# A change to a kernel

A Trainium2 kernel in raw Bass. Each change is traced through the code before it is run; then its result is given, and at the end why.

## The inputs

From the reference program:

~~~python
kernel_name = 'mk_adaln_d2_jaxref_r4_631f07'
~~~

The reference program's inputs, by name, type and shape:

~~~text
L0_attn_X: float32 [2, 2048, 256]
L0_attn_W_q: float32 [512, 256]
L0_attn_W_k: float32 [512, 256]
L0_attn_W_v: float32 [512, 256]
L0_attn_W_o: float32 [256, 512]
L0_attn_lambda_q1: float32 [16, 16]
L0_attn_lambda_k1: float32 [16, 16]
L0_attn_lambda_q2: float32 [16, 16]
L0_attn_lambda_k2: float32 [16, 16]
L0_attn_rms_scale: float32 [32]
L0_ffn_wg: float32 [256, 8]
L0_ffn_w1: float32 [8, 256, 512]
L0_ffn_w3: float32 [8, 256, 512]
L0_ffn_w2: float32 [8, 512, 256]
L0_c: float32 [2, 256]
L0_wmod: float32 [256, 1536]
L1_attn_wq: float32 [256, 256]
L1_attn_bq: float32 [256]
L1_attn_wk: float32 [256, 256]
L1_attn_bk: float32 [256]
L1_attn_wv: float32 [256, 256]
L1_attn_bv: float32 [256]
L1_attn_wo: float32 [256, 256]
L1_attn_bo: float32 [256]
L1_ffn_wg: float32 [256, 8]
L1_ffn_w1: float32 [8, 256, 1024]
L1_ffn_w2: float32 [8, 1024, 256]
L1_c: float32 [2, 256]
L1_wmod: float32 [256, 1536]
~~~

## The kernel

This version passes the check below. Parts that the changes do not touch are left out, as marked.

~~~python
from contextlib import ExitStack
import concourse.bass as bass
from concourse import mybir
F32 = mybir.dt.float32
BF16 = mybir.dt.bfloat16
I32 = mybir.dt.int32
ALU = mybir.AluOpType
ACT = mybir.ActivationFunctionType
AX = mybir.AxisListType
ds = bass.ds
P = 128
B, N, D = 2, 2048, 256
S = B * N
T = S // P
DC = D // P
GROUP = 512
GT = GROUP // P
NG = N // GROUP
H = 16
DV = 32
DH = 16
DQ = H * DV
NE = 8
CAP0, CAP1 = 1024, 512
# ... lines 25 to 32 left out
                      ("iota", P), ("part", 1), ("headof", NE), ("blockdiag", NE * 17), ("tile_of", T * NE),
# ... lines 34 to 63 left out
def wait_apart(engine, sem, value, passed):
    engine.wait_ge(sem, value)
    engine.sem_inc(passed, 1)
class Counted:
    def __init__(self, engine, sem, base=0):
        self.engine, self.sem, self.base, self.n = engine, sem, base, 0
    def then(self, instruction):
        self.n += 1
        instruction.then_inc(self.sem, 1)
        self.engine.wait_ge(self.sem, self.base + self.n)
# ... lines 74 to 77 left out
class Core:
    def __init__(self, nc, ctx):
        self.nc, self.ctx = nc, ctx
        sb = self.sb
# ... lines 82 to 86 left out
        self.rows = sb("rows", [P, 2, B, 4, D], F32)
        self.passed = ctx.enter_context(nc.semaphore("passed"))
    def sb(self, name, shape, dtype):
        return self.ctx.enter_context(self.nc.sbuf_tensor(name, shape, dtype))
    def c(self, name):
        a, b = CONSTS[name]
        return self.consts[:, a:b]
GATE_A, SHIFT_B, SCALE_B, GATE_B = range(4)
class stage(ExitStack):
# ... lines 96 to 98 left out
    def sb(self, n, shape, dtype):
        return self.enter_context(self.nc.sbuf_tensor(f"{self.name}_{n}", shape, dtype))
    def ps(self, n, shape, dtype=F32):
        return self.enter_context(self.nc.psum_tensor(f"{self.name}_{n}", shape, dtype))
    def sem(self, n):
        self.sems.append(self.enter_context(self.nc.semaphore(f"{self.name}_{n}")))
        return self.sems[-1]
# ... lines 106 to 111 left out
            def _(pool):
                for sem in self.sems:
                    pool.sem_clear(sem)
# ... lines 115 to 128 left out
        block = s.engines()
        units = [(layer, b, half) for layer in range(2) for b in range(B) for half in range(2)]
        @block.sync
        def _(sp):
            for layer in range(2):
                sp.dma_start(c[:, layer], cT[layer].rearrange("(k p) b -> p k b", p=P)).then_inc(small_in, 16)
            sp.dma_start(core.consts[:], consts).then_inc(small_in, 16)
            for layer in range(2):
                sp.dma_start(w[:, layer], wmod[layer].rearrange("(k p) n -> p k n", p=P)).then_inc(w_in, 16)
            sp.dma_start(core.x[:], X.rearrange("b (t p) d -> p (b t) d", p=P)).then_inc(x_in, 16)
            for n in range(3):
                sp.dma_start(w_first[:, n], wT[n].rearrange("(k p) n -> p k n", p=P)).then_inc(x_in, 16)
            sp.wait_ge(x_in, 64)
        @block.scalar
        def _(act):
            act.wait_ge(small_in, 48)
            act.activation(e[:], c[:], ACT.Exp, scale=-1.0).then_inc(c_exp, 1)
# ... lines 146 to 198 left out
        last = dve.bn_stats(stats[:, j], core.x[:, ds(g * GT + j, 1), :])
    chain.then_apart(last, core.passed)
    for j in range(GT):
        last = dve.bn_aggr(mv[:, j], stats[:, j])
# ... lines 203 to 211 left out
        last = dve.tensor_scalar(normed[:, j:j + 1, :], core.x[:, ds(g * GT + j, 1), :], mv[:, j, 0:1],
                                 rstd[:, j:j + 1], ALU.subtract, ALU.mult)
# ... lines 214 to 217 left out
        last = (b + 1) * NG - 1
# ... lines 219 to 224 left out
def project0(nc, core, w, qk_parts, v_rows):
    with stage(nc, "project0") as s:
# ... lines 227 to 231 left out
        SLOTS = 4
# ... lines 233 to 236 left out
        RING = 6
# ... lines 238 to 245 left out
        stored = [s.sem(f"stored{i}") for i in range(SLOTS)]
        v_stored = s.sem("v_stored")
        block = s.engines()
# ... lines 249 to 298 left out
        def _(pool):
            pool.sem_inc(parts_ok, SLOTS)
            def step(b, g, next_b, after):
                for o in range(QK):
                    pool.wait_ge(mid_ok, g * QK + o + 1)
                    pool.tensor_tensor(parts[:, o % SLOTS, 2], rest[:, o % SLOTS], parts[:, o % SLOTS, 1],
                                       ALU.subtract).then_inc(parts_ok, 1)
            run_flat(step)
# ... lines 307 to 390 left out
PAIR = 2
# ... lines 392 to 396 left out
STACKS = 3
class Head:
    def __init__(self, i, n):
        self.n, self.at, self.round = STACKS * i + n, n % STACKS, i + n // STACKS
def attention0(nc, core, qk_parts, v_rows, oT, sums, first, lambdas, rms_scale, woT):
    with stage(nc, "attention0") as s:
        RING_P, RING_S, RING_M, RING_O, RING_R = 8, 3, 3, 2, 4
# ... lines 404 to 419 left out
        loaded = [s.sem(f"loaded{i}") for i in range(STACKS)]
        stored = [s.sem(f"stored{i}") for i in range(RING_R)]
        block = s.engines()
        N_STEPS, N_MAX = len(STEPS), len(MAXIMA) + 1
        LOADS = len(RUNS[0]) + len(RUNS[1]) + 1
        PAIRS = N_STEPS // PAIR
# ... lines 426 to 448 left out
        def run(engine, step):
            def heads(i, n, rest):
                step(*(Head(i, n + ahead) if ahead < rest else None for ahead in range(3)))
            rounds = (HEADS - 2) // STACKS - 1
            step(None, Head(0, 0), Head(0, 1))
            heads(0, 0, 3)
            with engine.Fori(0, rounds) as i:
                for n in range(1, 1 + STACKS):
                    heads(i, n, 3)
            for n in range(1 + STACKS * rounds, HEADS):
                heads(0, n, HEADS - n)
        @block.sync
        def _(sp):
            def load(to):
                nx = to.n if isinstance(to.n, int) else sp.snap(to.n)
                for which, stack in ((0, qs[to.at]), (1, ks[to.at])):
                    for strip, part, count in RUNS[which]:
                        sp.dma_start(stack[strip * DH:(strip + count) * DH].rearrange("p a t -> p (a t)"),
                                     qk_parts[part:part + count, which, ds(nx, 1)].rearrange(
                                         "s n (d a) t -> s (n d) (a t)", a=2)).then_inc(loaded[to.at], 16)
                sp.dma_start(vh[to.at][:], v_rows[:, ds(nx, 1)].rearrange("(k p) n e -> p k (n e)", p=P))\
                    .then_inc(loaded[to.at], 16)
# ... lines 471 to 507 left out
            def store(head, turn):
                tile, slot = TURNS[turn - 1], (turn - 1) % RING_R
                h = head - 1 if turn == 0 else head
                h = h if isinstance(h, int) else sp.snap(h)
                wait_apart(sp, taken, head * Q_TILES + turn + RING_O, core.passed)
                for half in range(2):
                    rows = slice(half * 2 * DV, (half + 1) * 2 * DV)
                    sp.dma_start(oT[ds(h, 1), :, tile * GROUP:(tile + 1) * GROUP].rearrange(
                        "n e (u v t) -> v (n e) u t", v=2, t=P)[half], results[rows, slot, 0]).then_inc(stored[slot], 16)
                    sp.dma_start(sums[ds(h, 1), :, tile * GROUP:(tile + 1) * GROUP].rearrange(
                        "n e (u v t) -> v (n e) u t", v=2, t=P)[half],
                        results[half * 2 * DV:(half + 1) * 2 * DV:DV, slot, 1]).then_inc(stored[slot], 16)
# ... lines 520 to 527 left out
        def _(pool):
            def step(head, after, later):
                if head is not None:
                    for k in range(1, N_STEPS, 2):
                        pool.wait_ge(values_ok, head.n * N_STEPS + k + 1)
                        to, lo = (k - 1) % RING_P, left(k)
                        pool.tensor_tensor(probs[:, to, :, lo:], probs[:, to, :, lo:], probs[:, k % RING_P, :, lo:],
                                           ALU.add).then_inc(pair_ok, 1)
            run(pool, step)
# ... lines 537 to 601 left out
            def step(at_head, next_head, later):
                if at_head is None:
                    maxima(next_head.n, range(len(MAXIMA)))
                    return
                for k in range(N_STEPS):
                    whose, items = maxima_at(at_head.n, k, next_head, later)
                    if whose is not None:
                        maxima(whose.n, items)
# ... lines 610 to 748 left out
def out0_gates0(nc, core, first, oT, sums, wg, h_rows, scores):
    with stage(nc, "out0") as s:
        RING_H, RING_T = 3, 4
# ... lines 752 to 781 left out
        loaded = [s.sem(f"loaded{i}") for i in range(RING_H)]
        stored = [s.sem(f"stored{i}") for i in range(RING_T)]
        block = s.engines()
        h_view = h_rows.rearrange("(t p) c -> p t c", p=P)
        GROUPS = T // GT
# ... lines 787 to 789 left out
        def _(sp):
            def load(g):
                at = g % RING_H
                if g >= RING_H:
                    sp.wait_ge(turned_h, (g - RING_H + 1) * GT)
                    sp.wait_ge(turned_l, g - RING_H + 1)
                b, start = g // NG, g % NG * GROUP
                sp.dma_start(total[at][:], out_totals(sums, b, start)).then_inc(loaded[at], 16)
                sp.dma_start(heads[at][:], out_heads(oT, b, start)).then_inc(loaded[at], 16)
            def store(t):
                sp.wait_ge(h_ok, t + 1)
                sp.dma_start(h_view[:, t, 0:D], h[t % RING_T][:]).then_inc(stored[t % RING_T], 16)
# ... lines 802 to 992 left out
def gates(nc, core, layer, wg, h_rows, scores):
    with stage(nc, f"gates{layer}") as s:
# ... lines 995 to 1008 left out
        stored = [s.sem(f"stored{i}") for i in range(2)]
        block = s.engines()
        h_view = h_rows.rearrange("(t p) c -> p t c", p=P)
        LINKS = NORM_LINKS + 1
        def run(engine, step):
            for b in range(B):
                with engine.Fori(0, NG // 2) as i:
                    for at in range(2):
                        step(b, i * 2 + (b * NG + at), at)
# ... lines 1018 to 1023 left out
            def step(b, g, at):
                tile = sp.snap(g * GT)
                wait_apart(sp, h_ok, g + 2, core.passed)
                sp.dma_start(h_view[:, ds(tile, GT), 0:D], h[at][:]).then_inc(stored[at], 16)
# ... lines 1028 to 1109 left out
    for half in range(2):
        last = pe.matmul(ps_totals[:, half], flat[:, half * P:(half + 1) * P], core.c("ones"), start=True, stop=True)
# ... lines 1112 to 1115 left out
    for half in range(2):
        last = pe.matmul(out, totals[:, half], core.c("tile_before")[:, half * T * NE:(half + 1) * T * NE],
                         start=False, stop=half == 1)
    last.then_inc(sums_ok, 1)
def listing0(nc, core, place, slots):
    chunks = CAP0 // P
    with stage(nc, "list0") as s:
# ... lines 1123 to 1125 left out
        iota = s.sb("iota", [P, P], BF16)
        high = s.sb("high", [P, T, NE], F32)
        hot = s.sb("hot", [P, T * NE, chunks], F32)
        marks = s.sb("marks", [P, T, NE, 2, chunks], BF16)
        hot_low = [s.sb(f"hot_low{i}", [P, NE, P], BF16) for i in range(2)]
        zeros = s.sb("zeros", [P, P], BF16)
        tokens = s.sb("tokens", [P, NE, chunks], F32)
        ps = s.ps("ps_list", [P, NE, 2, chunks])
        steps, marks_ok, zero_ok, low_ok, low_used, done = (s.sem(n) for n in (
            "steps", "marks_ok", "zero_ok", "low_ok", "low_used", "done"))
        block = s.engines()
# ... lines 1137 to 1140 left out
            dve.tensor_copy(iota[:], core.c("iota"))
# ... lines 1142 to 1151 left out
            dve.tensor_scalar(flat[:, :, 0], hot[:], core.c("part"), None, ALU.mult)
# ... lines 1153 to 1187 left out
        add = s.sb("add", [P, NE], I32)
# ... lines 1189 to 1204 left out
        block = s.engines()
# ... lines 1206 to 1247 left out
        def _(pe):
            for i in range(ROUNDS):
                pe.wait_ge(count_ok, i + 1)
                pe.matmul(ps_3[:].rearrange("p n e -> p (n e)"), core.c("ones"),
                          counts[:].rearrange("p n e -> p (n e)"), start=True, stop=True).then_inc(total_ok, 1)
            pe.wait_ge(mask_ok, ROUNDS + 1)
            pe.matmul(ps_c[:], core.c("ones"), count[:], start=True, stop=True).then_inc(total_ok, 1)
            prefix(pe, core, equal, ps_totals, totals_ok, totals, (copied, 1), ps_rank, sums_ok)
            pe.wait_ge(mask_ok, ROUNDS + 2)
            prefix(pe, core, above, ps_totals, totals_ok, totals, (copied, 2), ps_place, sums_ok)
class Unit:
    def __init__(self, pair, n, per):
        if isinstance(pair, int):
            pair, n = pair + n // (2 * per), n % (2 * per)
        self.pair = pair + 1 if n >= 2 * per else pair
        self.u = pair * (2 * per) + n
        self.e = pair * 2 + n // per
        self.part, self.at = n % per, n // per % 2
def unit_steps(engine, per, step, ahead=1):
# ... lines 1267 to 1273 left out
def experts0(nc, core, h_rows, slots, w1, w3, w2, added):
    CH = CAP0 // P
    UC = GT
    MC = HID0 // P
    UNITS = 2 * NE
    with stage(nc, "experts0") as s:
        w_up = [[s.sb(f"w{n}_{i}", [P, DC, HID0], F32) for i in range(2)] for n in (1, 3)]
        w_down = [s.sb(f"w2_{i}", [P, MC, D], F32) for i in range(2)]
        index = [s.sb(f"index{i}", [P, CH], I32) for i in range(2)]
        rows = [s.sb(f"gathered{i}", [P, UC, D + NE], F32) for i in range(2)]
# ... lines 1284 to 1289 left out
        zeros = s.sb("zeros", [P, 4, D], F32)
# ... lines 1291 to 1299 left out
        gathered = [s.sem(f"gathered{i}") for i in range(2)]
        block = s.engines()
        @block.sync
        def _(sp):
            def load(e, at):
                for to, w in ((w_up[0], w1), (w_up[1], w3), (w_down, w2)):
                    sp.dma_start(to[at][:], w[ds(e, 1)].rearrange("e (k p) n -> p (e k) n", p=P)).then_inc(
                        w_in[at], 16)
# ... lines 1308 to 1319 left out
        def _(pool):
            pool.sem_inc(out_free, 2)
            def step(now, after):
                if after is not None:
# ... lines 1324 to 1326 left out
                    wait_apart(pool, scaled_ok, after.u + 1, core.passed)
                    for c in range(UC):
                        col = after.part * UC + c
                        pool.indirect_dma_start(
                            rows[after.part][:, c], None, h_rows,
                            bass.IndirectOffsetOnAxis(ap=index[after.at][:, col:col + 1], axis=0))\
                            .then_inc(gathered[after.part], 16)
                    if now is None and after.u == 1:
                        pool.wait_ge(zero_out, 16 * T // 4)
                if now is not None:
                    wait_apart(pool, out_ok, (now.u + 2) * 2, core.passed)
                    for c in range(UC):
                        col = now.part * UC + c
                        pool.indirect_dma_start(
                            added, bass.IndirectOffsetOnAxis(ap=index[now.at][:, col:col + 1], axis=0),
                            out[now.part][:, c], None, compute_op=ALU.add).then_inc(scattered, 16)
                    pool.wait_ge(scattered, (now.u + 1) * UC * 16)
                    pool.sem_inc(out_free, 1)
            unit_steps(pool, 2, step, ahead=2)
        @block.scalar
        def _(act):
            act.sem_inc(out_ok, 2)
            def step(now, after):
                if now is not None:
                    for m in range(MC):
                        act.wait_ge(up_ok, now.u * MC + m + 1)
                        act.activation(silu[:, m % 2], ps_a[m % 2][:], ACT.Silu).then_inc(silu_ok, 1)
                if after is not None:
                    act.wait_ge(turned, after.u + 2)
                    act.activation(xT[after.part][:], ps_t[:], ACT.Copy).then_inc(xT_ok, 1)
                if now is not None:
                    act.wait_ge(out_free, now.u + 1)
                    for n in range(2):
                        act.wait_ge(down_ok, now.u * 2 + n + 1)
                        act.activation(out[now.part][:, 2 * n:2 * n + 2], ps_y[n][:], ACT.Copy).then_inc(out_ok, 1)
            unit_steps(act, 2, step)
        @block.vector
        def _(dve):
            dve.memset(zeros[:], 0.0).then_inc(zero_ok, 1)
            dve.sem_inc(scaled_ok, 2)
            dve.sem_inc(hid_ok, 2)
            def step(now, after):
                if after is not None:
                    dve.wait_ge(gathered[after.part], (after.e + 1) * UC * 16)
                    dve.tensor_copy(score[after.part][:], rows[after.part][:, :, ds(after.e + D, 1)]).then_inc(score_ok, 1)
                    dve.wait_ge(score_ok, after.u + 1)
                    dve.wait_ge(turned, after.u + 1)
# ... lines 1374 to 1378 left out
                if now is not None:
                    for m in range(MC):
                        dve.wait_ge(silu_ok, now.u * MC + m + 1)
                        dve.tensor_tensor(hT[:, m], ps_b[m % 2][:], silu[:, m % 2], ALU.mult).then_inc(hid_ok, 1)
            unit_steps(dve, 2, step)
        @block.tensor
        def _(pe):
            pe.sem_inc(turned, 1)
            def step(now, after):
                if now is not None:
                    pe.wait_ge(xT_ok, now.u + 1)
                    if now.part == 0:
                        wait_apart(pe, w_in[now.at], now.pair * 48 + 48, core.passed)
                    for m in range(MC):
                        pe.wait_ge(hid_ok, now.u * MC + m + 1)
# ... lines 1394 to 1397 left out
                        last.then_inc(up_ok, 1)
                if after is not None:
# ... lines 1400 to 1404 left out
                    last.then_inc(turned, 1)
                if now is not None:
                    pe.wait_ge(hid_ok, (now.u + 1) * MC + 2)
                    for n in range(2):
                        pe.wait_ge(out_ok, now.u * 2 + n + 1)
# ... lines 1410 to 1413 left out
                        last.then_inc(down_ok, 1)
            unit_steps(pe, 2, step)
def project1(nc, core, added, wq, wk, wv, bq, bk, bv, qT, kT, v):
    with stage(nc, "project1") as s:
# ... lines 1418 to 1435 left out
        (w_in, gated_ok, x_ok, stats_ok, mean_ok, var_ok, std_ok, rstd_ok, normed_ok, turned,
         hT_ok, out_ok, exp_ok, high_ok, sum_ok, v_ok) = (s.sem(n) for n in names)
        extra_in = [s.sem(f"extra_in{i}") for i in range(2)]
        block = s.engines()
        @block.sync
        def _(sp):
            def load(g):
                if g >= 2:
                    sp.wait_ge(x_ok, g - 1)
                sp.dma_start(extra[g % 2][:], added.rearrange("(t p) d -> p t d", p=P)[:, g * GT:(g + 1) * GT])\
                    .then_inc(extra_in[g % 2], 16)
# ... lines 1447 to 1456 left out
        def _(pool):
            for g in range(B * NG):
                pool.wait_ge(extra_in[g % 2], (g // 2 + 1) * 16)
                pool.tensor_tensor(extra[g % 2][:], extra[g % 2][:], core.rows[:, 0, g // NG, GATE_B:GATE_B + 1]
                                   .broadcast_to([P, GT, D]), ALU.mult).then_inc(gated_ok, 1)
                pool.wait_ge(gated_ok, g + 1)
                pool.tensor_tensor(core.x[:, g * GT:(g + 1) * GT], core.x[:, g * GT:(g + 1) * GT], extra[g % 2][:],
                                   ALU.add).then_inc(x_ok, 1)
        @block.scalar
        def _(act):
# ... lines 1467 to 1469 left out
            def modulate(b, g):
                act.wait_ge(turned, g + 1)
                if g >= 2:
                    act.wait_ge(out_ok, (g - 1) * OUTS)
# ... lines 1474 to 1476 left out
            def step(b, g, next_b, after):
                if after is not None:
                    root(after)
                for o in range(QK):
                    act.wait_ge(out_ok, g * OUTS + o + 1)
                    if g > 0:
                        act.wait_ge(sum_ok, (g - 1) * QK + o + 1)
                    column = bias[:, o // DC, o % DC:o % DC + 1]
                    act.activation(exps[:, o], ps_o[o][:], ACT.Exp, bias=column).then_inc(exp_ok, 1)
                    act.activation(high[:, o], ps_o[o][:], ACT.Relu, bias=column).then_inc(high_ok, 1)
                if after is not None:
                    modulate(next_b, after)
# ... lines 1489 to 1493 left out
        def _(dve):
            def statistics(g):
                dve.wait_ge(x_ok, g + 1)
# ... lines 1497 to 1504 left out
            def normalise(g):
# ... lines 1506 to 1508 left out
                if g > 0:
                    dve.wait_ge(turned, g)
# ... lines 1511 to 1514 left out
            def step(b, g, next_b, after):
# ... lines 1516 to 1525 left out
                for n in range(VO):
                    dve.wait_ge(out_ok, g * OUTS + QK + n + 1)
# ... lines 1528 to 1536 left out
        def _(pe):
            def turn(g):
# ... lines 1539 to 1545 left out
                last.then_inc(turned, 1)
            def step(b, g, next_b, after):
                pe.wait_ge(hT_ok, (g + 1) * DC)
                for o in range(QK):
# ... lines 1550 to 1554 left out
                    last.then_inc(out_ok, 1)
                if after is not None:
                    turn(after)
                for n in range(VO):
# ... lines 1559 to 1565 left out
                    last.then_inc(out_ok, 1)
# ... lines 1567 to 1569 left out
def linear1(nc, core, wo, bo, qT, kT, v):
# ... lines 1571 to 1573 left out
    with stage(nc, "linear1") as s:
# ... lines 1575 to 1578 left out
        PAIR = 2
        ROWS = PAIR * DH
# ... lines 1581 to 1590 left out
        zeros = s.sb("zeros", [P, 2 * NE * 32], BF16)
# ... lines 1592 to 1600 left out
        (w_in, ready, k_copied, v_copied, q_ok, a_ok, masked_ok, k_turned, k_ok, out_ok, outT_ok, state_in, state_ok, turned,
         den_ok, o_ok, o_turned, oT_ok, y_ok, y_sum, y_done, x_ok) = (s.sem(n) for n in names)
        block = s.engines()
        def run(engine, first, step):
            for b in range(B):
# ... lines 1606 to 1611 left out
                with engine.Fori(0, CHUNKS // 2 - 2) as i:
# ... lines 1613 to 1618 left out
        def _(sp):
            sp.dma_start(w[:], wo.rearrange("(k p) n -> p k n", p=P)).then_inc(w_in, 16)
            sp.dma_start(bias[:], bo.partition_broadcast(P)).then_inc(w_in, 16)
            sp.wait_ge(w_in, 32)
        @block.gpsimd
        def _(pool):
            pool.sem_inc(x_ok, 1)
            pool.wait_ge(ready, 1)
            def step(b, old, now, new, newer, at):
                if newer is not None:
                    wait_apart(pool, k_turned, newer + 1, core.passed)
                    pool.tensor_copy(kc[at][:], kT[:, :, ds(newer * P, P)]).then_inc(k_copied, 1)
                if new is not None:
                    wait_apart(pool, state_in, new + 1, core.passed)
                    pool.tensor_copy(vp[1 - at][:, :, 0:DH].rearrange("p (a h) e -> p a h e", a=1),
                                     v[:, ds(new, 1), :].rearrange("p a (h e) -> p a h e", h=H)).then_inc(v_copied, 1)
                if old is not None:
                    wait_apart(pool, y_done, old + 1, core.passed)
                    pool.tensor_tensor(core.x[:, ds(old, 1), :], core.x[:, ds(old, 1), :],
                                       y[:].unsqueeze(1), ALU.add).then_inc(x_ok, 1)
            run(pool, lambda b: None, step)
        @block.scalar
        def _(act):
            def step(b, old, now, new, newer, at):
                if newer is not None:
                    act.wait_ge(a_ok, newer + 1)
                    for n, heads in enumerate(("first_heads", "second_heads")):
                        act.activation(q_one[at][:, :, n], qT[:, :, ds(newer * P, P)], ACT.Identity,
# ... lines 1647 to 1651 left out
                if now is not None:
                    act.wait_ge(turned, now + 1)
                    act.wait_ge(out_ok, now + 1)
# ... lines 1655 to 1659 left out
            run(act, lambda b: None, step)
        @block.vector
        def _(dve):
# ... lines 1663 to 1665 left out
            dve.memset(zeros[:], 0.0).then_inc(ready, 1)
            dve.sem_inc(masked_ok, 2)
            dve.wait_ge(w_in, 32)
            def first(b):
                if b > 0:
                    dve.wait_ge(out_ok, b * CHUNKS)
                dve.memset(state[:], 0.0).then_inc(state_ok, 1)
            def step(b, old, now, new, newer, at):
                if new is not None:
                    dve.wait_ge(a_ok, new + 3)
                    for half in range(2):
                        tiles = slice(half * TILES // 2, (half + 1) * TILES // 2)
# ... lines 1678 to 1685 left out
                if old is not None:
                    dve.wait_ge(y_ok, old + 2)
                    dve.wait_ge(x_ok, old + 1)
                    dve.tensor_tensor(y[:], ps_x[:, 1], bias[:], ALU.add).then_inc(y_sum, 1)
                    dve.wait_ge(y_sum, old + 1)
                    dve.tensor_tensor(y[:], y[:], core.rows[:, 1, b, GATE_A], ALU.mult).then_inc(y_done, 1)
                if now is not None:
                    dve.wait_ge(turned, now + 2)
# ... lines 1694 to 1699 left out
            run(dve, first, step)
        @block.tensor
        def _(pe):
            pe.sem_inc(state_in, 2)
            pe.sem_inc(turned, 1)
            pe.sem_inc(y_ok, 1)
            pe.sem_inc(a_ok, 2)
            pe.sem_inc(k_turned, 2)
            pe.wait_ge(ready, 1)
            pe.wait_ge(w_in, 32)
            def first(b):
                pe.wait_ge(state_ok, b * CHUNKS + b + 1)
                pe.matmul(ps_s[:].rearrange("p g h e -> p (g h e)"), core.ident_bf[:], zeros[:], start=True,
                          stop=False, skip_group_check=True)
            def step(b, old, now, new, newer, at):
                if new is not None:
# ... lines 1716 to 1718 left out
                    for hg in range(HG):
                        for r in range(TILES):
                            rows = slice(r * ROWS, (r + 1) * ROWS)
                            last = pe.matmul(ps_a[:, r, hg].rearrange("p n t -> p (n t)"), kc[1 - at][rows, hg],
                                             q_one[1 - at][rows, hg].rearrange("p n t -> p (n t)"), start=True,
                                             stop=True, tile_position=(r * ROWS, 0))
                    last.then_inc(a_ok, 1)
                if now is not None:
                    pe.wait_ge(state_ok, now + (b + 1))
                    for g4 in range(G4):
                        hg, half = g4 // 2, g4 % 2
                        pe.matmul(ps_out[:, g4:g4 + 1], state[:, hg, 4 * half:4 * half + 4].rearrange("p h e -> p (h e)"),
                                  qT[:, hg:hg + 1, ds(now * P, P)], start=(g4 == 0), stop=False, skip_group_check=True)
# ... lines 1732 to 1737 left out
                if now is not None:
# ... lines 1739 to 1746 left out
                    last.then_inc(out_ok, 1)
# ... lines 1748 to 1758 left out
                if now is not None:
# ... lines 1760 to 1763 left out
                    last.then_inc(turned, 1)
# ... lines 1765 to 1770 left out
            run(pe, first, step)
def route1(nc, core, scores, source, weight):
    with stage(nc, "route1") as s:
# ... lines 1774 to 1780 left out
        steps, mask_ok, sums_ok, totals_ok, copied = (s.sem(n) for n in (
            "steps", "mask_ok", "sums_ok", "totals_ok", "copied"))
        block = s.engines()
# ... lines 1784 to 1787 left out
        def _(dve):
            link = Counted(dve, steps).then
# ... lines 1790 to 1794 left out
            dve.tensor_tensor(mask[:], wide, experts, ALU.is_equal).then_inc(mask_ok, 1)
            copy_totals(dve, (totals_ok, 1), ps_totals, totals, copied)
            dve.wait_ge(sums_ok, 1)
            link(dve.tensor_scalar(other[:], ps_place[:], float(CAP1), None, ALU.is_lt))
            link(dve.tensor_tensor(mask[:], mask[:], other[:], ALU.mult))
            link(dve.tensor_tensor(other[:], mask[:], scores[:], ALU.mult))
            link(dve.tensor_reduce(weight[:], other[:], AX.X, ALU.add))
            link(dve.tensor_tensor(other[:], ps_place[:], bases, ALU.add))
            link(dve.tensor_scalar(other[:], other[:], float(-S), None, ALU.add))
            link(dve.tensor_tensor(other[:], other[:], mask[:], ALU.mult))
            link(dve.tensor_reduce(row[:], other[:], AX.X, ALU.add))
            link(dve.tensor_scalar(source[:], row[:], float(S), None, ALU.add))
        @block.tensor
# ... lines 1808 to 1814 stand in the diff
        low_i = s.sb("low_i", [P, T], I32)
        high_i = s.sb("high_i", [P, T], I32)
        low = s.sb("low", [P, T], BF16)
# ... lines 1818 to 1827 stand in the diff
        def _(dve):
            chain = Counted(dve, steps)
            dve.tensor_single_scalar(low_i[:], source[:], P - 1, ALU.bitwise_and)
            dve.tensor_single_scalar(high_i[:], source[:], 7, ALU.arith_shift_right)
            chain.then(dve.tensor_copy(iota[:], core.c("iota")))
            dve.tensor_copy(low[:], low_i[:])
            chain.then(dve.tensor_copy(high[:], high_i[:]))
            chain.then(dve.tensor_tensor(hot[:], high[:].unsqueeze(2).broadcast_to([P, T, COLS]),
# ... lines 1836 to 1841 stand in the diff
            for n in range(T // PART):
                part = slice(n * PART, (n + 1) * PART)
                dve.tensor_tensor(hot_low[:, part], low[:, part].unsqueeze(2).broadcast_to([P, PART, P]),
# ... lines 1845 to 1851 stand in the diff
            for t in range(T):
                if t % PART == 0:
                    pe.wait_ge(low_ok, t // PART + 1)
# ... lines 1855 to 1861 stand in the diff
    with stage(nc, "experts1") as s:
        w_up = [s.sb(f"w1_{i}", [P, DC, HID1], F32) for i in range(2)]
        w_down = [s.sb(f"w2_{i}", [P, MC, D], F32) for i in range(2)]
        index = [s.sb(f"index{i}", [P, CH], I32) for i in range(2)]
        rows = [s.sb(f"gathered{i}", [P, CH, D], F32) for i in range(2)]
# ... lines 1867 to 1883 stand in the diff
            def load(e, at):
                for to, w in ((w_up, w1), (w_down, w2)):
                    sp.dma_start(to[at][:], w[ds(e, 1)].rearrange("e (k p) n -> p (e k) n", p=P)).then_inc(
# ... lines 1887 to 1914 stand in the diff
                    pool.tensor_copy(index[after.at][:], slots[:, ds(after.e * CH, CH)]).then_inc(index_ok, 1)
                    wait_apart(pool, index_ok, after.e + 1, core.passed)
                    for c in range(CH):
                        pool.indirect_dma_start(
# ... lines 1919 to 1924 stand in the diff
            act.sem_inc(out_ok, 2)
            def step(now, after):
                if now is not None:
                    for m in range(0, MC, 2):
                        act.wait_ge(up_ok, now.u * MC + m + 1)
                        act.activation(hT[:, m], ps_a[m % RING][:], ACT.Relu).then_inc(hid_ok, 1)
                if after is not None:
# ... lines 1932 to 1944 stand in the diff
                        dve.wait_ge(up_ok, now.u * MC + m + 1)
                        dve.tensor_scalar(hT[:, m], ps_a[m % RING][:], 0.0, None, ALU.max).then_inc(relu_ok, 1)
            unit_steps(dve, 1, step)
        @block.tensor
        def _(pe):
            pe.sem_inc(turned, 2)
            def step(now, after):
                if now is not None:
                    pe.wait_ge(xT_ok, now.u + 1)
                    wait_apart(pe, w_in[now.at], now.pair * 32 + 32, core.passed)
                    for m in range(MC):
                        if m >= RING:
                            pe.wait_ge((hid_ok, relu_ok)[m % 2], now.u * (MC // 2) + (m - RING) // 2 + 1)
                        for k in range(DC):
                            last = pe.matmul(ps_a[m % RING][:], w_up[now.at][:, k, m * P:(m + 1) * P],
                                             xT[now.at][:, k], start=(k == 0), stop=(k == DC - 1))
                        last.then_inc(up_ok, 1)
                if after is not None:
                    wait_apart(pe, gathered[after.at], after.pair * (CH * 16) + CH * 16, core.passed)
                    for k in range(DC):
                        for j in range(CH):
                            last = pe.transpose(ps_t[:, k, j * P:(j + 1) * P], rows[after.at][:, j, k * P:(k + 1) * P],
                                                core.c("ident"))
                    last.then_inc(turned, 1)
                if now is not None:
                    pe.wait_ge(hid_ok, (now.u + 1) * (MC // 2))
                    pe.wait_ge(relu_ok, (now.u + 1) * (MC // 2))
                    for n in range(2):
                        pe.wait_ge(out_ok, now.u * 2 + n + 1)
                        for c in range(2):
                            for m in range(MC):
                                last = pe.matmul(ps_y[n][:, c], hT[:, m, (2 * n + c) * P:(2 * n + c + 1) * P],
# ... lines 1977 to 2033 stand in the diff
    v_rows = nc.dram_tensor("v_rows", (N, HEADS, DV), F32, kind="Internal").ap()
    oT = nc.dram_tensor("heads_out", (HEADS, 2 * DV, N), F32, kind="Internal").ap()
    sums = nc.dram_tensor("exp_sums", (HEADS, 2, N), F32, kind="Internal").ap()
# ... lines 2037 to 2043 stand in the diff
            w_first = s.sb("wqkv", [P, 3, DC, DQ], F32)
            setup(nc, core, X, consts, (cT0, cT1), (wmod0, wmod1), (wq0, wk0, wv0), w_first)
            project0(nc, core, w_first, qk_parts, v_rows)
        scores = core.sb("scores", [P, T, NE], F32)
        with stage(nc, "second") as s:
            first = OutFirst(s)
            attention0(nc, core, qk_parts, v_rows, oT, sums, first, (lq1, lk1, lq2, lk2), rms_scale, wo0)
            out0_gates0(nc, core, first, oT, sums, wg0, h0_rows, scores)
        place = core.sb("place", [P, T, NE], F32)
        slots0 = core.sb("slots0", [P, NE, CAP0 // P], I32)
        slots1 = core.sb("slots1", [P, NE * CAP1 // P], I32)
        route0(nc, core, scores, place)
        listing0(nc, core, place, slots0)
        experts0(nc, core, h0_rows, slots0[:].rearrange("p e c -> p (e c)"), e_w1, e_w3, e_w2, added)
        with stage(nc, "linear") as s:
            qT = s.sb("qT", [P, DC, S], F32)
            kT = s.sb("kT", [P, DC, S], F32)
            v = s.sb("v", [P, T, D], F32)
            project1(nc, core, added, wq1, wk1, wv1, bq1, bk1, bv1, qT, kT, v)
            linear1(nc, core, wo1, bo1, qT, kT, v)
        gates(nc, core, 1, wg1, h1_rows, scores)
# ... lines 2065 to 2073 stand in the diff
    from concourse.bass_utils import run_bass_kernel_spmd
    def turned(name):
        return np.ascontiguousarray(np.asarray(inputs[name]).T)
    def interleaved(name):
        w = turned(name)
        return np.ascontiguousarray(w.reshape(D, H, 2, DH).transpose(0, 1, 3, 2).reshape(D, DQ))
    def plain(name):
        return np.ascontiguousarray(np.asarray(inputs[name]))
    arrays = {
        "X": plain("L0_attn_X"), "consts": constants(np),
        "cT0": turned("L0_c"), "wmod0": plain("L0_wmod"), "cT1": turned("L1_c"), "wmod1": plain("L1_wmod"),
        "wq0": interleaved("L0_attn_W_q"), "wk0": interleaved("L0_attn_W_k"), "wv0": turned("L0_attn_W_v"),
        "wo0": turned("L0_attn_W_o"), "lq1": plain("L0_attn_lambda_q1"), "lk1": plain("L0_attn_lambda_k1"),
# ... lines 2087 to 2091 left out
        "bo1": plain("L1_attn_bo"), "wg1": plain("L1_ffn_wg"), "f_w1": plain("L1_ffn_w1"), "f_w2": plain("L1_ffn_w2"),
    }
    nc = bacc.Bacc("TRN2", target_bir_lowering=False, num_devices=1)
    given = {name: nc.dram_tensor(f"in_{name}", a.shape, mybir.dt.from_np(a.dtype), kind="ExternalInput").ap()
             for name, a in arrays.items()}
    result = nc.dram_tensor("result", (B, N, D), F32, kind="ExternalOutput").ap()
    program(nc, **given, result=result)
    done = run_bass_kernel_spmd(nc, [{f"in_{name}": a for name, a in arrays.items()}], core_ids=[0])
    return done.results[0]["result"]
~~~

## The check

Each version is built for the chip and then run in the instruction-level simulator with its race detector on. The run must end, and the outputs must be finite and agree with the reference within bounds. A version can fail by a data race, a semaphore race, a deadlock, NaN or inf, wrong values, a read of memory that it has not written, or a refusal by the build. The simulator fills memory that was never written with NaN and refuses most reads of bytes that still belong to an earlier tile.

## Change 1, to the kernel above

~~~diff
--- before.py
+++ after.py
@@ -1808,7 +1808,7 @@
         def _(pe):
             pe.wait_ge(mask_ok, 1)
             prefix(pe, core, mask, ps_totals, totals_ok, totals, (copied, 1), ps_place, sums_ok)
-def listing1(nc, core, source, slots):
+def listing1(nc, core, source, slots, targets):
     COLS = NE * CAP1 // P
     PART = T // 4
     with stage(nc, "list1") as s:
@@ -1818,10 +1818,12 @@
         high = s.sb("high", [P, T], F32)
         iota = s.sb("iota", [P, P], BF16)
         hot = s.sb("hot", [P, T, COLS], F32)
-        marks = s.sb("marks", [P, T, 2, COLS], BF16)
+        marks = s.sb("marks", [P, T, 3, COLS], BF16)
         hot_low = s.sb("hot_low", [P, T, P], BF16)
         tokens = s.sb("tokens", [P, COLS], F32)
-        ps = s.ps("ps_list", [P, 2, COLS])
+        ps = s.ps("ps_list", [P, 3, COLS])
+        empty = s.sb("empty", [P, COLS], F32)
+        spare = s.sb("spare", [P, 1], F32)
         steps, marks_ok, low_ok, done = (s.sem(n) for n in ("steps", "marks_ok", "low_ok", "done"))
         block = s.engines()
         @block.vector
@@ -1836,6 +1838,7 @@
                                          core.c("iota")[:, 0:COLS].unsqueeze(1).broadcast_to([P, T, COLS]),
                                          ALU.is_equal))
             dve.tensor_scalar(marks[:, :, 0], hot[:], core.c("part"), None, ALU.mult)
+            dve.tensor_copy(marks[:, :, 2], hot[:])
             tiles = core.c("tile_of").rearrange("p (t e) -> p t e", e=NE)[:, :, 0:1]
             dve.tensor_tensor(marks[:, :, 1], hot[:], tiles.broadcast_to([P, T, COLS]), ALU.mult)\
                 .then_inc(marks_ok, 1)
@@ -1845,7 +1848,11 @@
                                   iota[:].unsqueeze(1).broadcast_to([P, PART, P]), ALU.is_equal).then_inc(low_ok, 1)
             dve.wait_ge(done, 1)
             chain.then(dve.tensor_scalar(tokens[:], ps[:, 1], float(P), None, ALU.mult))
-            chain.then(dve.tensor_tensor(slots[:], tokens[:], ps[:, 0], ALU.add))
+            dve.tensor_scalar(spare[:], core.c("part"), float(S), None, ALU.add)
+            chain.then(dve.tensor_scalar(empty[:], ps[:, 2], -1.0, 1.0, ALU.mult, ALU.add))
+            chain.then(dve.tensor_tensor(tokens[:], tokens[:], ps[:, 0], ALU.add))
+            chain.then(dve.tensor_copy(slots[:], tokens[:]))
+            chain.then(dve.scalar_tensor_tensor(targets[:], empty[:], spare[:, 0:1], tokens[:], ALU.mult, ALU.add))
         @block.tensor
         def _(pe):
             pe.wait_ge(marks_ok, 1)
@@ -1855,7 +1862,7 @@
                 last = pe.matmul(ps[:].rearrange("p w c -> p (w c)"), hot_low[:, t],
                                  marks[:, t].rearrange("p w c -> p (w c)"), start=(t == 0), stop=(t == T - 1))
             last.then_inc(done, 1)
-def experts1(nc, core, h_rows, slots, w1, w2, outputs):
+def experts1(nc, core, h_rows, slots, targets, w1, w2, outputs):
     CH = CAP1 // P
     MC = HID1 // P
     RING = 4
@@ -1867,17 +1874,18 @@
         xT = [s.sb(f"xT{i}", [P, DC, GROUP], F32) for i in range(2)]
         hT = s.sb("hidT", [P, MC, GROUP], F32)
         out = [s.sb(f"out{i}", [P, CH, D], F32) for i in range(2)]
-        zeros = s.sb("zeros", [1, D], F32)
+        target = [s.sb(f"target{i}", [P, CH], I32) for i in range(2)]
+        zeros = s.sb("zeros", [P, GT, D], F32)
         ps_t = s.ps("ps_t", [P, DC, GROUP])
         ps_a = [s.ps(f"ps_a{i}", [P, GROUP]) for i in range(RING)]
         ps_y = [s.ps(f"ps_y{i}", [P, 2, D]) for i in range(2)]
         names = ("zero_ok", "zero_out", "index_ok", "turned", "xT_ok", "up_ok", "hid_ok", "relu_ok", "down_ok",
-                 "out_ok")
-        (zero_ok, zero_out, index_ok, turned, xT_ok, up_ok, hid_ok, relu_ok, down_ok, out_ok) = (
+                 "out_ok", "target_ok", "out_free", "scattered")
+        (zero_ok, zero_out, index_ok, turned, xT_ok, up_ok, hid_ok, relu_ok, down_ok, out_ok, target_ok,
+         out_free, scattered) = (
             s.sem(n) for n in names)
         w_in = [s.sem(f"w_in{i}") for i in range(2)]
         gathered = [s.sem(f"gathered{i}") for i in range(2)]
-        stored = [s.sem(f"stored{i}") for i in range(2)]
         block = s.engines()
         @block.sync
         def _(sp):
@@ -1887,28 +1895,20 @@
                         w_in[at], 16)
             load(0, 0)
             load(1, 1)
-            for at in range(2):
-                sp.sem_inc(stored[at], 16)
             sp.wait_ge(zero_ok, 1)
-            sp.dma_start(outputs[S:S + 1, :], zeros[:]).then_inc(zero_out, 16)
-            sp.wait_ge(zero_out, 16)
-            def store(e, at):
-                start = e * CAP1 if isinstance(e, int) else sp.snap(e * CAP1)
-                wait_apart(sp, out_ok, e * 2 + 4, core.passed)
-                sp.dma_start(outputs[ds(start, CAP1)].rearrange("(c p) d -> p c d", p=P), out[at][:]).then_inc(
-                    stored[at], 16)
+            for n in range(T // GT):
+                sp.dma_start(outputs[n * GROUP:(n + 1) * GROUP].rearrange("(t p) d -> p t d", p=P), zeros[:])\
+                    .then_inc(zero_out, 16)
+            sp.dma_start(outputs[S:S + P], zeros[:, 0]).then_inc(zero_out, 16)
             with sp.Fori(0, NE // 2 - 1) as i:
                 for at in range(2):
                     e = sp.snap(2 * i + (at + 2))
-                    store(2 * i + at, at)
+                    wait_apart(sp, down_ok, 4 * i + 2 * (at + 1), core.passed)
                     load(e, at)
-            for at in range(2):
-                store(NE - 2 + at, at)
-            for at in range(2):
-                sp.wait_ge(stored[at], (NE // 2 + 1) * 16)
+            sp.wait_ge(scattered, NE * CH * 16)
         @block.gpsimd
         def _(pool):
-            pool.memset(zeros[:], 0.0).then_inc(zero_ok, 1)
+            pool.sem_inc(out_free, 2)
             def step(now, after):
                 if after is not None:
                     wait_apart(pool, turned, after.u + 1, core.passed)
@@ -1919,6 +1919,18 @@
                             rows[after.at][:, c], None, h_rows,
                             bass.IndirectOffsetOnAxis(ap=index[after.at][:, c:c + 1], axis=0))\
                             .then_inc(gathered[after.at], 16)
+                    if now is None:
+                        pool.wait_ge(zero_out, 16 * (T // GT + 1))
+                if now is not None:
+                    pool.tensor_copy(target[now.at][:], targets[:, ds(now.e * CH, CH)]).then_inc(target_ok, 1)
+                    wait_apart(pool, target_ok, now.e + 1, core.passed)
+                    wait_apart(pool, out_ok, now.e * 2 + 4, core.passed)
+                    for c in range(CH):
+                        pool.indirect_dma_start(
+                            outputs, bass.IndirectOffsetOnAxis(ap=target[now.at][:, c:c + 1], axis=0),
+                            out[now.at][:, c], None, compute_op=ALU.add).then_inc(scattered, 16)
+                    wait_apart(pool, scattered, (now.e + 1) * (CH * 16), core.passed)
+                    pool.sem_inc(out_free, 1)
             unit_steps(pool, 1, step)
         @block.scalar
         def _(act):
@@ -1932,13 +1944,14 @@
                     act.wait_ge(turned, after.u + 3)
                     act.activation(xT[after.at][:], ps_t[:], ACT.Copy).then_inc(xT_ok, 1)
                 if now is not None:
-                    act.wait_ge(stored[now.at], now.pair * 16 + 16)
+                    act.wait_ge(out_free, now.u + 1)
                     for n in range(2):
                         act.wait_ge(down_ok, now.u * 2 + n + 1)
                         act.activation(out[now.at][:, 2 * n:2 * n + 2], ps_y[n][:], ACT.Copy).then_inc(out_ok, 1)
             unit_steps(act, 1, step)
         @block.vector
         def _(dve):
+            dve.memset(zeros[:], 0.0).then_inc(zero_ok, 1)
             def step(now, after):
                 if now is not None:
                     for m in range(1, MC, 2):
@@ -1977,57 +1990,48 @@
                                                  w_down[now.at][:, m], start=(m == 0), stop=(m == MC - 1))
                         last.then_inc(down_ok, 1)
             unit_steps(pe, 1, step)
-def finish(nc, core, outputs, source, weight, result):
-    HALF = 4
-    RING = 2 * HALF
+def finish(nc, core, outputs, weight, result):
+    RING = 4
     with stage(nc, "finish") as s:
-        index = [s.sb(f"index{i}", [P, HALF], I32) for i in range(2)]
-        rows = [s.sb(f"rows{i}", [P, 1, D], F32) for i in range(RING)]
-        gated = s.sb("gated", [P, RING, 1, D], F32)
-        index_ok, gated_ok, x_ok, out = (s.sem(n) for n in ("index_ok", "gated_ok", "x_ok", "out"))
-        gathered = [s.sem(f"gathered{i}") for i in range(RING)]
+        rows = [s.sb(f"rows{i}", [P, GT, D], F32) for i in range(RING)]
+        gated = s.sb("gated", [P, 2 * GT, D], F32)
+        gated_ok, x_ok, out = (s.sem(n) for n in ("gated_ok", "x_ok", "out"))
+        loaded = [s.sem(f"loaded{i}") for i in range(RING)]
         block = s.engines()
-        PAIRS = T // B // RING
-        def run(engine, step):
-            for b in range(B):
-                with engine.Fori(b * PAIRS, (b + 1) * PAIRS) as i:
-                    step(b, i)
-        @block.gpsimd
-        def _(pool):
-            def step(b, i):
-                for half in range(2):
-                    wait_apart(pool, gated_ok, i * RING + (half + 1) * HALF, core.passed)
-                    pool.tensor_copy(index[half][:], source[:, ds(i * RING + half * HALF, HALF)]).then_inc(index_ok, 1)
-                    wait_apart(pool, index_ok, i * 2 + (half + 1), core.passed)
-                    for n in range(HALF):
-                        pool.indirect_dma_start(rows[half * HALF + n][:, 0], None, outputs,
-                                                bass.IndirectOffsetOnAxis(ap=index[half][:, n:n + 1], axis=0))\
-                            .then_inc(gathered[half * HALF + n], 16)
-            run(pool, step)
-        @block.vector
-        def _(dve):
-            dve.sem_inc(gated_ok, RING)
-            def step(b, i):
-                for n in range(RING):
-                    t = i * RING + n
-                    dve.wait_ge(gathered[n], i * 16 + 16)
-                    dve.scalar_tensor_tensor(gated[:, n], rows[n][:], weight[:, ds(t, 1)],
-                                             core.rows[:, 1, b, GATE_B:GATE_B + 1], ALU.mult, ALU.mult)\
-                        .then_inc(gated_ok, 1)
-                    dve.wait_ge(gated_ok, t + 1 + RING)
-                    dve.tensor_tensor(core.x[:, ds(t, 1), :], core.x[:, ds(t, 1), :], gated[:, n], ALU.add)\
-                        .then_inc(x_ok, 1)
-            run(dve, step)
+        GROUPS = T // GT
         @block.sync
         def _(sp):
             view = result.rearrange("b (t p) d -> p (b t) d", p=P)
-            def step(b, i):
-                for half in range(2):
-                    tile = sp.snap(i * RING + half * HALF)
-                    wait_apart(sp, x_ok, i * RING + (half + 1) * HALF, core.passed)
-                    sp.dma_start(view[:, ds(tile, HALF)], core.x[:, ds(tile, HALF)]).then_inc(out, 16)
-            run(sp, step)
-            sp.wait_ge(out, B * PAIRS * 2 * 16)
+            def load(g):
+                if g >= RING:
+                    sp.wait_ge(gated_ok, (g - RING + 1) * GT)
+                sp.dma_start(rows[g % RING][:], outputs[g * GROUP:(g + 1) * GROUP].rearrange("(t p) d -> p t d", p=P))\
+                    .then_inc(loaded[g % RING], 16)
+            for g in range(RING):
+                load(g)
+            for g in range(GROUPS):
+                if g + RING < GROUPS:
+                    load(g + RING)
+                sp.wait_ge(x_ok, (g + 1) * GT)
+                sp.dma_start(view[:, g * GT:(g + 1) * GT], core.x[:, g * GT:(g + 1) * GT]).then_inc(out, 16)
+            sp.wait_ge(out, GROUPS * 16)
+        @block.vector
+        def _(dve):
+            for t in range(T):
+                g, n = t // GT, t % (2 * GT)
+                dve.wait_ge(loaded[g % RING], (g // RING + 1) * 16)
+                if t >= 2 * GT:
+                    dve.wait_ge(x_ok, t - 2 * GT + 1)
+                dve.scalar_tensor_tensor(gated[:, n], rows[g % RING][:, t % GT], weight[:, t:t + 1],
+                                         core.rows[:, 1, t // (T // B), GATE_B], ALU.mult, ALU.mult).then_inc(gated_ok, 1)
+                if t >= 1:
+                    last = t - 1
+                    dve.wait_ge(gated_ok, last + 1)
+                    dve.tensor_tensor(core.x[:, last], core.x[:, last], gated[:, last % (2 * GT)], ALU.add)\
+                        .then_inc(x_ok, 1)
+            dve.wait_ge(gated_ok, T)
+            dve.tensor_tensor(core.x[:, T - 1], core.x[:, T - 1], gated[:, (T - 1) % (2 * GT)], ALU.add)\
+                .then_inc(x_ok, 1)
 def program(nc, X, consts, cT0, wmod0, cT1, wmod1, wq0, wk0, wv0, wo0, lq1, lk1, lq2, lk2, rms_scale, wg0, e_w1,
             e_w3, e_w2, wq1, bq1, wk1, bk1, wv1, bv1, wo1, bo1, wg1, f_w1, f_w2, result):
     qk_parts = nc.dram_tensor("qk_parts", (3, 2, HEADS, DV, N), BF16, kind="Internal").ap()
@@ -2037,7 +2041,7 @@
     h0_rows = nc.dram_tensor("h0_rows", (S, D + NE), F32, kind="Internal").ap()
     added = nc.dram_tensor("experts0_sum", (S, D), F32, kind="Internal").ap()
     h1_rows = nc.dram_tensor("h1_rows", (S, D), F32, kind="Internal").ap()
-    outputs = nc.dram_tensor("experts1_out", (S + 1, D), F32, kind="Internal").ap()
+    outputs = nc.dram_tensor("experts1_out", (S + P, D), F32, kind="Internal").ap()
     with ExitStack() as ctx:
         core = Core(nc, ctx)
         with stage(nc, "first") as s:
@@ -2065,9 +2069,10 @@
         source = core.sb("source", [P, T], I32)
         weight = core.sb("weight", [P, T], F32)
         route1(nc, core, scores, source, weight)
-        listing1(nc, core, source, slots1)
-        experts1(nc, core, h1_rows, slots1, f_w1, f_w2, outputs)
-        finish(nc, core, outputs, source, weight, result)
+        targets = core.sb("targets", [P, NE * CAP1 // P], I32)
+        listing1(nc, core, source, slots1, targets)
+        experts1(nc, core, h1_rows, slots1, targets, f_w1, f_w2, outputs)
+        finish(nc, core, outputs, weight, result)
 def kernel(**inputs):
     import numpy as np
     from concourse import bacc
~~~

### Trace

1. The diff, hunk by hunk.
- `listing1` gains a `targets` argument. `marks` goes from 2 to 3 planes, `ps` from [P,2,32] to [P,3,32], and `empty` [P,32] and `spare` [P,1] are new.
- DVE copies `hot` into `marks[:, :, 2]`. After `done` it computes `spare`, `empty`, `tokens`, `slots` and `targets`.
- `experts1` gains `target` (two [P,4] I32 buffers), `zeros` [P,4,256], and the semaphores `target_ok`, `out_free` and `scattered`. `stored` goes.
- SP zeroes all of `outputs` plus 128 spare rows, and reloads weights on `down_ok`.
- Pool loses the memset and gains scatters with add. ACT waits on `out_free`. DVE does the memset.
- `finish` is rewritten with plain loads: ring of 4 `rows`, `gated` of 8.
- `program`: `outputs` becomes (S + P, D), and `targets` is allocated as [P,32] I32.

2. `listing1` shapes. COLS = 8*512/128 = 32. `ps` holds 96 fp32, 384 bytes, inside one bank. The matmul streams 96 bf16 columns of `marks[:, t]`, contiguous as `p w c`. All three planes are written before the first matmul: planes 0 and 2 carry no increment, but plane 1 follows them on DVE with `.then_inc(marks_ok, 1)`. The Trainium skill gives VectorE a strict FIFO queue and says the next op does not start until the pipe empties, so completion of the last covers the earlier two.

3. Is `spare` visible to its reader? It is written without an increment, then `empty`, `tokens` and `slots` are each followed by a wait through `chain.then`. The reader `scalar_tensor_tensor` is the fourth instruction after it, past three completion waits. The documented hazard of a [P,1] scalar read stale by the very next op does not arise.

4. Operands. `empty` reads only `ps[:, 2]`; the in-place `tokens` add reads SBUF plus `ps[:, 0]`, a single PSUM tensor input. `targets` reads SBUF only. All start at partition 0.
Values: a filled slot has count 1, so `empty` = 0 and target = token. An empty slot has tokens = 0, so target = 4096 + p, at most 4223, exact in fp32 and inside S + P rows. A dropped token has source 4096, so high = 32, which matches no column of 0..31; it fills nothing.

5. Zeroing. DVE memsets `zeros`, and SP waits `zero_ok` >= 1. T // GT = 8 DMAs of 512 rows cover 0..4095, then `outputs[S:S + P]` covers 4096..4223. `zero_out` ends at 9*16 = 144. Pool waits 16*(8+1) = 144 under `if now is None`. The body of `unit_steps` is left out; with `ahead=1` the prologue must be a call with only `after`, as `step` in every engine expects. No add precedes that wait.

6. Weight reload. `down_ok` starts at 0 and gains 2 per unit. At i=0, at=0 the wait is 2 (unit 0 ended) and expert 2 loads; at=1 waits 4. At i=2, at=1 it waits 12, when unit 5 has ended, and loads expert 7 into slot 1. The Trainium skill states that MATMULs complete in order, so the last down matmul also covers the reads of `w_up`. PE had waited for `w_in[at]` in full beforehand, so two loads of one slot do not share the count in flight.

7. Pool and ACT cycle.
- First trip: gather unit 0, wait zeroing; then gather unit 1 (`turned` starts at 2), then wait `out_ok` >= 4.
- PE does up 0, turns unit 1 (already gathered), and does down 0 with `out_ok` waits 1 and 2 met by the initial 2. ACT passes `out_free` >= 1 with the initial 2 and raises `out_ok` to 4. Pool scatters unit 0; `scattered` reaches 64; `out_free` becomes 3.
- Middle: Pool gathers unit 2 after `turned` >= 3. PE's turn of unit 2 may wait for that, but unit 0 needs nothing later, so no cycle closes.
- ACT at unit 2 waits `out_free` >= 3, the scatter of unit 0, before overwriting `out[0]`.
- Last: unit 7 waits `out_ok` >= 18 = 2 + 16, and `scattered` >= 512 = NE*CH*16, also SP's final wait.

8. `target[now.at]`: the copy signals `target_ok`, waited as now.e + 1, before the DMA reads offsets. Its next write is two units on, after `scattered` covered the earlier use. With per = 1, e equals u, so the counts match.

9. Can destination rows repeat? Within one DMA an empty slot goes to S + p with p differing per partition, and tokens are distinct. Across the four DMAs of a unit nothing waits in between. A slot is column `high`, partition `low`, and an expert's tokens fill its 512 slots from the front (the `bases` definition is out of sight). An expert with fewer than 384 tokens leaves column 3 empty and part of column 2 empty, so both DMAs add into the same S + p rows while in flight. The Trainium skill says such adds can lose writes. `finish` reads only rows 0..4095, so no result depends on them, and the data stay finite.
Whether this is reported depends on the expert counts, and on whether the detector treats accumulates of one queue by their run-time rows. Neither is settled by the lines. Across units the full `scattered` wait orders them. This remains open as a possible race.

10. `finish` loads. `load(4)` waits `gated_ok` >= 4, tiles 0..3 read from `rows[0]`. `load(7)` waits 16. DVE waits `loaded[g % 4]` >= (g // 4 + 1)*16, so 16 for groups 0..3 and 32 for 4..7. SP's store of group 3 waits `x_ok` >= 16, which DVE meets in iteration t = 16 after group 4, already issued at g = 0. No cycle.

11. `finish` sums. At t = 8, slot 0 of `gated` needs `x_ok` >= 1; seven adds were issued by then. At t = 31 the wait is `x_ok` >= 24, with 30 issued. Each add waits `gated_ok` >= last + 1. The tail adds tile 31 and SP's store reaches `x_ok` 32. Batch index t // 16 is right, and token t*128 + p matches the `(t p)` view. Dropped tokens read the zeroed row, times weight 0.

12. Weighing. Counts, ring reuse, values and shapes close; the SBUF growth in `experts1` is about 3 KiB, and the total cannot be formed from the printed lines. The riskiest new access is the scatter with add: real rows are closed by unique tokens and the `scattered` wait, while the spare rows can be hit by two DMAs in flight. That needs an expert below 384 tokens and a detector that resolves indirect rows. The likelier forecast is a pass, with a data race as the main alternative.

Verdict before the run: it passes the check (chance of passing: 68 in 100).

### Result

The version failed with a data race.

~~~text
RaceCondition: Single-core race (core 0)
READ(experts1_out) without proper synchronization with prior op WRITE(experts1_out) that updates experts1_scattered to 112, but this READ only waited on experts1_scattered >= 64 since its last clear or decrement (32 increments before that are not counted). Both are SDMA packets (numbered per (queue, engine) ring, over the whole run, in the order their producers registered them): prior is packet #146 on SWDGE queue 0 (qPoolDynamic) engine 15; current is packet #147 on SWDGE queue 0 (qPoolDynamic) engine 15: same ring (engine 15), but no packet from #146 up to (not including) #147 carries DMB, a [cut]
Prior Instruction I-21516 :  PL DMACopy out=[dt.float32@experts1_out_set:[[256, 4224], [1, 256]]] in=[dt.float32@experts1_out1_set+512:[[1024, 128], [1, 256]], dt.int32@experts1_target1_set+2:[[4, 128], [1, 1]], R[Pool_last_index_21514]] queue=qPoolDynamic mode=Copy oob_is_err=True cce_op=AluOpType.add single_packet=False ant_dge_precooked=False  update:S[experts1_scattered]+=16
Current Instruction I-21519 :  PL DMACopy out=[dt.float32@experts1_out_set:[[256, 4224], [1, 256]]] in=[dt.float32@experts1_out1_set+768:[[1024, 128], [1, 256]], dt.int32@experts1_target1_set+3:[[4, 128], [1, 1]], R[Pool_last_index_21517]] queue=qPoolDynamic mode=Copy oob_is_err=True cce_op=AluOpType.add single_packet=False ant_dge_precooked=False  update:S[experts1_scattered]+=16
~~~

## Trying a fix

Step 9 found this. The pair is expert 1's scatters c=2 (`+512`, raising `experts1_scattered` to 112) and c=3 (`+768`), covered only to 64; the message is cut after DMB. Each scatter needs a completion wait before the next; the unit's closing wait, moved inward, supplies it without new rows.

~~~diff
--- before.py
+++ after.py
@@ -1930,5 +1930,5 @@
                             outputs, bass.IndirectOffsetOnAxis(ap=target[now.at][:, c:c + 1], axis=0),
                             out[now.at][:, c], None, compute_op=ALU.add).then_inc(scattered, 16)
-                    wait_apart(pool, scattered, (now.e + 1) * (CH * 16), core.passed)
+                        wait_apart(pool, scattered, now.e * (CH * 16) + (c + 1) * 16, core.passed)
                     pool.sem_inc(out_free, 1)
             unit_steps(pool, 1, step)
~~~

Before c=3 of expert 1, Pool now waits for 112, so c=2 has landed. At c=3 the count equals the old 64 * (e + 1), keeping `out_free` and SP's 512 valid. Only one scatter is in flight, so no increment is ambiguous, and its completion needs no later instruction. No space is added. The remaining risk is a fault hidden in later units or in the rewritten `finish`, whose printed counts close. Chance of passing: 88 in 100.

The patched version passed the check.

The pass confirms that a wait after every scatter removes the reported overlap; the patched version was not run on a chip. The patch cures the fault but adds more order than needed: scatters to distinct token rows now wait too, so the four scatters of a unit no longer overlap. The other place to mend is `spare` in `listing1`, with a row range for each column and a larger `outputs`, zeroed like the rest. Likely expert 1 is below 384 tokens; its count is not printed, nor is the definition of `bases`, on which the filling from the front rests.

## Why change 1 failed

The deciding rule is the one for DMA that step 9 leans on: an accumulate reads its destination and writes it later, and within one ring a read after an earlier write is not ordered. Before the change each expert stored its slots by a plain DMA into its own block of CAP1 rows, so an empty slot shared a row with no other slot.

On a chip an add could be lost, but only in rows from 4096 up, which `finish` never loads. The result is unharmed; only the checker objects.

The trace in hindsight. Step 9 reached the cause: "both DMAs add into the same S + p rows while in flight". It then left the report open, on the expert counts and on the detector, and step 12 forecast a pass; that is where it went wrong. That "`finish` reads only rows 0..4095" keeps the values right but does not order accesses, and the check fails on any data race.

The printed code leaned the other way. NE * CAP1 = 4096 = S, so every dropped token leaves an empty slot, and one expert of eight below 384, against a mean of at most 512, suffices. The `empty` and `spare` lines exist for such slots. Step 12 should have ranked the race first.

The doubt about one queue had half an answer: by the rule that step 9 cites, accumulates can be lost even from the same ring, so a shared queue gives no order between these adds. On the detector, the printed report names c=2 and c=3 of expert 1, though the scatters of expert 0 had no waits between them either. This suggests that it goes by the run-time rows.

`experts0` issues a similar group of adds and passes; likely its lists are full, so rows within a unit differ. The patched version showed no second fault.

To carry over. When DMAs accumulate into run-time rows, as with empty slots sent to spare rows, check that the rows differ between all DMAs in flight together, not only within one DMA, or wait for each DMA's completion before the next; rows that nobody reads can still race.
